# Returning the last expert's results to token order with one-hot matmuls on chip instead of a DRAM scatter

A Trainium2 kernel in raw Bass, reviewed for correctness before it was run.

## The reference

~~~python
import numpy as np
import jax
import jax.numpy as jnp
def _softmax(x, axis=-1):
    return jax.nn.softmax(x, axis=axis)
def _gelu(x):
    return jax.nn.gelu(x, approximate=True)
def _silu(x):
    return jax.nn.silu(x)
def _sigmoid(x):
    return jax.nn.sigmoid(x)
def _layernorm(x, axis=-1, eps=1e-05):
    m = jnp.mean(x, axis=axis, keepdims=True)
    v = jnp.var(x, axis=axis, keepdims=True)
    return (x - m) / jnp.sqrt(v + eps)
def _scatter_add(tgt, idx, src, axis=0):
    return tgt.at[idx].add(src)
def _segment_sum(src, seg, n):
    return jax.ops.segment_sum(src, seg, n)
kernel_name = 'mk_flamingo_gated_d1_seqx_r8_79acd5'
def setup_inputs(seed: int=0):
    np.random.seed(seed)
    _w = jnp.asarray
    def _rec_inputs():
        import jax
        import jax.numpy as jnp
        _rk = jax.random.key(seed)
        x = -0.0002928 + 1 * jax.random.normal(jax.random.fold_in(_rk, 1), (2, 512, 128), jnp.float32)
        _lenS = 512 - jax.random.randint(jax.random.fold_in(_rk, 7), (2,), 0, max(1, 512 // 4) + 1, jnp.int32)
        _lenS2 = 154 - jax.random.randint(jax.random.fold_in(_rk, 8), (2,), 0, max(1, 154 // 4) + 1, jnp.int32)
        _ctx_1024P = jax.random.normal(jax.random.fold_in(_rk, 11), (2, 16, 128), jnp.float32)
        _ctx_1024c = jax.random.dirichlet(jax.random.fold_in(_rk, 511), 0.3 * jnp.ones((16,), jnp.float32), (2, 154))
        _ctx_1024t = jnp.einsum('bsk,bkd->bsd', _ctx_1024c, _ctx_1024P)
        _ctx_1024t = _ctx_1024t * jax.lax.rsqrt(jnp.mean(jnp.square(_ctx_1024t)) + 1e-12) * 0.953939
        ctx_1024 = -1.39393e-06 + 0.999914 * (_ctx_1024t + 0.3 * jax.random.normal(jax.random.fold_in(_rk, 611), (2, 154, 128), jnp.float32))
        _g = jax.random.normal(jax.random.fold_in(_rk, 9001), (2, 1), jnp.float32)
        _g = jnp.sign(_g) * jnp.maximum(jnp.abs(_g), 1.0) + (_g == 0) * 1.0
        g_xattn = _g[0]
        g_ffn = _g[1]
        return (x, ctx_1024, g_xattn, g_ffn)
    x, ctx_1024, g_xattn, g_ffn = _rec_inputs()
    def _L0_xattn_setup():
        import jax, jax.numpy as jnp
        import numpy as np
        EMBED_DIM = 128
        NUM_HEADS = 16
        HEAD_DIM = EMBED_DIM // NUM_HEADS
        key = jax.random.key(seed)
        ks = jax.random.split(key, 7)
        B, S, E = (2, 256, EMBED_DIM)
        scale = 1.0 / np.sqrt(E)
        return {'query': jax.random.normal(ks[0], (B, S, E), dtype=jnp.float32), 'key': jax.random.normal(ks[1], (B, S, E), dtype=jnp.float32), 'value': jax.random.normal(ks[2], (B, S, E), dtype=jnp.float32), 'Wq': jax.random.normal(ks[3], (E, E), dtype=jnp.float32) * scale, 'Wk': jax.random.normal(ks[4], (E, E), dtype=jnp.float32) * scale, 'Wv': jax.random.normal(ks[5], (E, E), dtype=jnp.float32) * scale, 'Wo': jax.random.normal(ks[6], (E, E), dtype=jnp.float32) * scale}
    _L0_xattn_all = _L0_xattn_setup()
    _L0_xattn_in = {k: v for k, v in _L0_xattn_all.items() if k in ('Wq', 'Wk', 'Wv', 'Wo')}
    del _L0_xattn_all
    def _L0_ffn_setup():
        import jax, jax.numpy as jnp
        import numpy as np
        DIM = 128
        N_EXPERTS = 8
        TOPK = 2
        CAPACITY_FACTOR = 1.25
        B, S = (2, 256)
        def _moe(x, Wr, W1, b1, W2, b2):
            Bsz, Sl, D = x.shape
            E = Wr.shape[1]
            T = Bsz * Sl
            capacity = max(1, int(T * CAPACITY_FACTOR / E))
            xt = x.reshape(T, D)
            probs_full = jax.nn.softmax(xt @ Wr, axis=-1)
            topv, topi = jax.lax.top_k(probs_full, TOPK)
            topv = topv / jnp.sum(topv, axis=-1, keepdims=True)
            onehot = jax.nn.one_hot(topi, E, dtype=x.dtype)
            rank = jnp.cumsum(onehot, axis=0)
            keep = (rank <= capacity).astype(x.dtype) * onehot
            w = jnp.einsum('tk,tke->te', topv, keep)
            h = jax.nn.gelu(jnp.einsum('td,edf->etf', xt, W1) + b1[:, None, :], approximate=False)
            y = jnp.einsum('etf,efd->etd', h, W2) + b2[:, None, :]
            out = jnp.einsum('te,etd->td', w, y)
            return out.reshape(Bsz, Sl, D)
        key = jax.random.key(seed)
        ks = jax.random.split(key, 6)
        D, E, F = (DIM, N_EXPERTS, 4 * DIM)
        x = jax.random.normal(ks[0], (B, S, D), dtype=jnp.float32)
        Wr = jax.random.normal(ks[1], (D, E), dtype=jnp.float32) * (1.0 / np.sqrt(D))
        W1 = jax.random.normal(ks[2], (E, D, F), dtype=jnp.float32) * (1.0 / np.sqrt(D))
        b1 = jnp.zeros((E, F), dtype=jnp.float32)
        W2 = jax.random.normal(ks[3], (E, F, D), dtype=jnp.float32) * (1.0 / np.sqrt(F))
        b2 = jnp.zeros((E, D), dtype=jnp.float32)
        return {'x': x, 'Wr': Wr, 'W1': W1, 'b1': b1, 'W2': W2, 'b2': b2}
    _L0_ffn_all = _L0_ffn_setup()
    _L0_ffn_in = {k: v for k, v in _L0_ffn_all.items() if k in ('Wr', 'W1', 'b1', 'W2', 'b2')}
    del _L0_ffn_all
    return {'x': x, 'ctx_1024': ctx_1024, 'g_xattn': g_xattn, 'g_ffn': g_ffn, 'L0_xattn_Wq': _L0_xattn_in['Wq'], 'L0_xattn_Wk': _L0_xattn_in['Wk'], 'L0_xattn_Wv': _L0_xattn_in['Wv'], 'L0_xattn_Wo': _L0_xattn_in['Wo'], 'L0_ffn_Wr': _L0_ffn_in['Wr'], 'L0_ffn_W1': _L0_ffn_in['W1'], 'L0_ffn_b1': _L0_ffn_in['b1'], 'L0_ffn_W2': _L0_ffn_in['W2'], 'L0_ffn_b2': _L0_ffn_in['b2']}
def reference(x, ctx_1024, g_xattn, g_ffn, L0_xattn_Wq, L0_xattn_Wk, L0_xattn_Wv, L0_xattn_Wo, L0_ffn_Wr, L0_ffn_W1, L0_ffn_b1, L0_ffn_W2, L0_ffn_b2):
    import jax
    import jax.numpy as jnp
    def _L0_xattn_ref(query, key, value, Wq, Wk, Wv, Wo):
        import jax, jax.numpy as jnp
        import numpy as np
        EMBED_DIM = 128
        NUM_HEADS = 16
        HEAD_DIM = EMBED_DIM // NUM_HEADS
        B, Sq, E = query.shape
        Sk = key.shape[1]
        H, D = (NUM_HEADS, HEAD_DIM)
        def split_heads(x, S):
            return x.reshape(B, S, H, D).transpose(0, 2, 1, 3)
        Q = split_heads(query @ Wq.T, Sq)
        K = split_heads(key @ Wk.T, Sk)
        V = split_heads(value @ Wv.T, Sk)
        scores = jnp.einsum('bhqd,bhkd->bhqk', Q, K) / jnp.sqrt(jnp.float32(D))
        causal = jnp.tril(jnp.ones((Sq, Sk), dtype=bool))
        scores = jnp.where(causal[None, None, :, :], scores, -jnp.inf)
        attn = jax.nn.softmax(scores, axis=-1)
        attn = jnp.nan_to_num(attn, nan=0.0)
        out = jnp.einsum('bhqk,bhkd->bhqd', attn, V)
        out = out.transpose(0, 2, 1, 3).reshape(B, Sq, E)
        return out @ Wo.T
    def _L0_ffn_ref(x, Wr, W1, b1, W2, b2):
        import jax, jax.numpy as jnp
        import numpy as np
        DIM = 128
        N_EXPERTS = 8
        TOPK = 2
        CAPACITY_FACTOR = 1.25
        B, S = (2, 256)
        def _moe(x, Wr, W1, b1, W2, b2):
            Bsz, Sl, D = x.shape
            E = Wr.shape[1]
            T = Bsz * Sl
            capacity = max(1, int(T * CAPACITY_FACTOR / E))
            xt = x.reshape(T, D)
            probs_full = jax.nn.softmax(xt @ Wr, axis=-1)
            topv, topi = jax.lax.top_k(probs_full, TOPK)
            topv = topv / jnp.sum(topv, axis=-1, keepdims=True)
            onehot = jax.nn.one_hot(topi, E, dtype=x.dtype)
            rank = jnp.cumsum(onehot, axis=0)
            keep = (rank <= capacity).astype(x.dtype) * onehot
            w = jnp.einsum('tk,tke->te', topv, keep)
            h = jax.nn.gelu(jnp.einsum('td,edf->etf', xt, W1) + b1[:, None, :], approximate=False)
            y = jnp.einsum('etf,efd->etd', h, W2) + b2[:, None, :]
            out = jnp.einsum('te,etd->td', w, y)
            return out.reshape(Bsz, Sl, D)
        return _moe(x, Wr, W1, b1, W2, b2)
    x = x + jnp.tanh(g_xattn[0]) * _L0_xattn_ref(_layernorm(x, axis=-1), ctx_1024, ctx_1024, L0_xattn_Wq, L0_xattn_Wk, L0_xattn_Wv, L0_xattn_Wo)
    x = x + jnp.tanh(g_ffn[0]) * _L0_ffn_ref(_layernorm(x, axis=-1), L0_ffn_Wr, L0_ffn_W1, L0_ffn_b1, L0_ffn_W2, L0_ffn_b2)
    return x
_drawn_inputs = setup_inputs
def setup_inputs(seed=0):
    import zlib
    import numpy as np
    out = dict(_drawn_inputs(seed))
    spreads = {'L0_ffn_b1': (0.0, 0.1), 'L0_ffn_b2': (0.0, 0.1)}
    factors = {}
    for name, (base, spread) in spreads.items():
        noise = np.random.default_rng([zlib.crc32(name.encode()), seed]).standard_normal(out[name].shape)
        drawn = base * np.exp(spread * noise) if base else spread * noise
        out[name] = jnp.asarray(drawn.astype(out[name].dtype))
    for name, factor in factors.items():
        out[name] = (out[name] * factor).astype(out[name].dtype)
    return out
~~~

## The kernel before

This version passed the check below.

Parts that the change does not touch are left out, as marked.

~~~python
from contextlib import ExitStack
import concourse.bass as bass
from concourse import mybir
F32 = mybir.dt.float32
F32R = mybir.dt.float32r
BF16 = mybir.dt.bfloat16
F16 = mybir.dt.float16
U32 = mybir.dt.uint32
ALU = mybir.AluOpType
ACT = mybir.ActivationFunctionType
AX = mybir.AxisListType
P = 128
B, S, D = 2, 512, 128
C = 154
H, HD = 16, 8
T = B * S
NT = T // P
QT = S // P
C1 = C - P
CP = P + 32
Q1 = S - P
E, F = 8, 512
FC = F // P
TOPK = 2
CAP = max(1, int(T * 1.25 / E))
SLOTS = TOPK * CAP
ST = -(-SLOTS // P)
LAST = SLOTS - (ST - 1) * P
ROW = 132
SCALE = float(HD) ** -0.5
NEG = -1e30
EPS = 1e-5
FAR = 8192.0
NG = 4 * B
VW = 32
SPLIT_FIRST = 4
ON_CHIP = 2
PRODUCTS = ((0, 0), (0, 1), (1, 0))
# ... lines 39 to 42 left out
def build(nc, x, ctxT, gx, gf, wqT, wkT, wvT, woT, wr, w1, b1T, w2, b2T, out):
    with ExitStack() as stack:
        def sb(name, shape, dt=F32):
            return stack.enter_context(nc.sbuf_tensor(name, shape, dt))
        def psum(name, shape, dt=F32):
            return stack.enter_context(nc.psum_tensor(name, shape, dt))
        def sem(name):
            return stack.enter_context(nc.semaphore(name))
        slots = nc.dram_tensor("slots", (E * SLOTS, ROW), F32, kind="Internal").ap()
        results = nc.dram_tensor("results", (TOPK * T, D), F32, kind="Internal").ap()
        X = sb("X", [P, NT, D])
        CT = sb("CT", [P, B, P + 4 * 32])
        WQ, WK, WV, WO = (sb(n, [P, D]) for n in ("WQ", "WK", "WV", "WO"))
        WR = sb("WR", [P, E])
# ... lines 57 to 60 left out
        G = sb("G", [P, 2])
# ... lines 62 to 121 left out
        WOT = wo_wr[:, 0:D]
        WRC = wo_wr[:, D:D + E]
        WOR = sb("WOR", [P, E])
# ... lines 125 to 147 left out
        def sel(e, t):
            return sel_first[:, e, t, :] if t < QT else sel_last[:, e, t - QT, :]
        xsT = q_all[:, 0:2 * 2 * SLOTS].rearrange("p (t w s) -> p t w s", t=2, w=2)
        hT = late[:, 0:2 * FC * SLOTS].rearrange("p (t c s) -> p t c s", t=2, c=FC)
        hT_part = shared[:, 0:2 * 2 * FC * SLOTS].rearrange("p (t w c s) -> p t w c s", t=2, w=2, c=FC)
        w1_part = w1_all[:, :].rearrange("p (e w f) -> p e w f", e=E, w=2)
        w2_low = sb("w2_low", [P, SPLIT_FIRST, 2, FC, D], F32R)
        w2_high = q_pack_all[:, 0:(E - SPLIT_FIRST) * 2 * FC * D].rearrange(
            "p (e w c d) -> p e w c d", e=E - SPLIT_FIRST, w=2, c=FC)
        def gathered(e):
            return ((sc1, av)[e] if e < ON_CHIP else turn[e % 2])[:, 0:SLOTS]
        def w1_whole(e):
            return W1[:, e % 2] if e < SPLIT_FIRST else w_late[:, e - SPLIT_FIRST, 0]
        def w2_whole(e):
            return W2[:, e % 2] if e < SPLIT_FIRST else w_late[:, e - SPLIT_FIRST, 1].rearrange(
                "p (c d) -> p c d", c=FC)
        def w2_part(e):
            return w2_low[:, e] if e < SPLIT_FIRST else w2_high[:, e - SPLIT_FIRST]
        y = p1[:, :, :].rearrange("p t (n d) -> p t n d", d=D)
        gelu_first = sb("gelu_first", [P, 1])
        yT = sb("yT", [P, 2, ST * P])
        result_of = sb("result_of", [P, E, ST], U32)
        yk = xn_all[:, :].rearrange("p (n k d) -> p n k d", k=TOPK, n=NT)
        fin = X
        sc = psum("sc", [P, 4, 512])
        sc1 = psum("sc1", [P, 512])
        av = psum("av", [P, 512])
        turn = [psum(f"turn{n}", [P, 512]) for n in range(2)]
        x_in = [sem(f"x_in{b}") for b in range(B)]
        ctx_in, ctx_rep, wk_in, wv_in, wq_in, wo_in, small_in = (
            sem(n) for n in ("ctx_in", "ctx_rep", "wk_in", "wv_in", "wq_in", "wo_in", "small_in"))
        w_in = [sem(f"w_in{e}") for e in range(E)]
        pool_step = sem("pool_step")
        zero_ready = sem("zero_ready")
        consts1, consts2, consts3 = sem("consts1"), sem("consts2"), sem("consts3")
        laid = sem("laid")
        vec_step = sem("vec_step")
        var_ready, rstd_ready, xn_ready = sem("var_ready"), sem("rstd_ready"), sem("xn_ready")
        kv_ps, kT_ready, v_ready = (sem(n) for n in ("kv_ps", "kT_ready", "v_ready"))
        minus_ready, k_packed_ps, k_packed = sem("minus_ready"), sem("k_packed_ps"), sem("k_packed")
        q_packed_ps, q_packed = sem("q_packed_ps"), sem("q_packed")
        kT_split, kTr_first, kTr_ready, k_ready = sem("kT_split"), sem("kTr_first"), sem("kTr_ready"), sem("k_ready")
        xnT_ps, xnT_ready, q_ps, q_high, q_ready = (
            sem(n) for n in ("xnT_ps", "xnT_ready", "q_ps", "q_high", "q_ready"))
        turn_full, turn_free = sem("turn_full"), sem("turn_free")
        pack_ready = sem("pack_ready")
        sc_full, sc_free, pv_done = sem("sc_full"), sem("sc_free"), sem("pv_done")
        masked = sem("masked")
        oT_ready = sem("oT_ready")
        w_high, w_split, w_late_split = sem("w_high"), sem("w_split"), sem("w_late_split")
        upto_cleared = sem("upto_cleared")
        cleared, zeroed = sem("cleared"), sem("zeroed")
        gate_ready = sem("gate_ready")
        rows_ready = sem("rows_ready")
        onehot_ready, slot_ready = sem("onehot_ready"), sem("slot_ready")
        centre_ready, router_ready = sem("centre_ready"), sem("router_ready")
        diff_ready, ediff_ready = sem("diff_ready"), sem("ediff_ready")
        sent = sem("sent")
        shift_ready = sem("shift_ready")
        sel_ready, rows_high, rows_split = sem("sel_ready"), sem("rows_high"), sem("rows_split")
        xs_in = [sem(f"xs_in{e}") for e in range(E)]
        xsT_high = sem("xsT_high")
        xsT_ps, xsT_ready = sem("xsT_ps"), sem("xsT_ready")
        h_ps, h_ready, h_split = sem("h_ps"), sem("h_ready"), sem("h_split")
        yT_ps, yT_ready, y_ps, y_ready = sem("yT_ps"), sem("yT_ready"), sem("y_ps"), sem("y_ready")
        back = [sem(f"back{n}") for n in range(2)]
        padded, result_rows = sem("padded"), sem("result_rows")
        yk_in = [sem(f"yk_in{n}") for n in range(4)]
        weights_ready, second_ready = sem("weights_ready"), sem("second_ready")
        fin_ready, stored = sem("fin_ready"), sem("stored")
        x_d = x.rearrange("(n p) d -> p n d", p=P)
        out_d = out.rearrange("(n p) d -> p n d", p=P)
        res_d = results.rearrange("(n p k) d -> p n (k d)", p=P, k=TOPK)
        blocks = ((0, QT), (QT, NT))
        NPIECES = 4
        BESIDE = [(5, 0, 0), (6, 0, 2)]
        BEHIND = [(5, 0, 1), (6, 0, 3)]
        ROUTER = {2: "weights", 3: 0, 5: 1}
        maxima_todo = [(b, qt, *h) for b in range(B) for i in range(4) for qt in range(QT)
                       for h in groups_of_heads(qt) if h[0] // 4 == i]
        shares = (7, 8, 6, 6, 6, 5, 5, 1)
        maxima_first = maxima_todo[:shares[0]]
        FIRST_HEADS = 6
        def maxima_beside(g, n):
            todo = maxima_todo[sum(shares[:g + 1]):sum(shares[:g + 2])]
            cut = (0, 1, 2, 3, 4, 5, None) if g else (0, 1, 2, 4, 5, 6, None)
            return todo[cut[n]:cut[n + 1]]
        turns = shares[0] * ["maximum"] + [("pack", 0)]
        for g in range(NG + 2):
            turns += ["maximum" for n in (0, 1) for _ in maxima_beside(g, n)]
            turns += [("fold", g - 2)] if g >= 2 else []
            turns += ["maximum" for _ in maxima_beside(g, 2)]
            turns += ["after" for when, _, _ in BESIDE if when == g]
# ... lines 241 to 248 left out
        def _(sp):
            sp.dma_start(X[:, 0:QT, :], x_d[:, 0:QT, :]).then_inc(x_in[0], 16)
            sp.dma_start(CT[:, :, 0:C], ctxT[:, :, 0:C]).then_inc(ctx_in, 16)
            sp.dma_start(CT[:, :, C:CP], ctxT[:, :, 0:CP - C]).then_inc(ctx_in, 16)
            sp.dma_start(X[:, QT:NT, :], x_d[:, QT:NT, :]).then_inc(x_in[1], 16)
            sp.dma_start(WV[:, :], wvT).then_inc(wv_in, 16)
            sp.wait_ge(zero_ready, 1)
            sp.dma_start(slots.rearrange("(p n) r -> p n r", p=P),
                         slot0[:, :].unsqueeze(1).to_broadcast([P, E * SLOTS // P, ROW])).then_inc(laid, 16)
            sp.dma_start(results.rearrange("(p n) d -> p n d", p=P),
                         zeros[:, :].unsqueeze(1).to_broadcast([P, TOPK * T // P, D])).then_inc(laid, 16)
            sp.dma_start(G[:, 0:1], gx.partition_broadcast(P)).then_inc(small_in, 16)
            sp.dma_start(G[:, 1:2], gf.partition_broadcast(P)).then_inc(small_in, 16)
            sp.dma_start(WR[:, :], wr).then_inc(small_in, 16)
            sp.dma_start(B1[:, :, :], b1T).then_inc(small_in, 16)
            sp.dma_start(WO[:, :], woT).then_inc(wo_in, 16)
            sp.dma_start(B2[:, :], b2T).then_inc(wo_in, 16)
            for e in range(E):
                if 2 <= e < SPLIT_FIRST:
                    sp.wait_ge(w_split, e - 1)
                if e == SPLIT_FIRST:
                    sp.wait_ge(pv_done, NG - 1)
                if e == SPLIT_FIRST + 2:
                    sp.wait_ge(pv_done, NG)
                sp.dma_start(w1_whole(e), w1[e]).then_inc(w_in[e], 16)
                sp.dma_start(w2_whole(e), w2[e].rearrange("(c p) d -> p c d", p=P)).then_inc(w_in[e], 16)
            sp.wait_ge(sent, 16 * NT * TOPK)
            sp.wait_ge(xsT_ps, ON_CHIP)
            for e in (ON_CHIP, *range(ON_CHIP), *range(ON_CHIP + 1, E)):
                r = slice(0, ROW) if e >= ON_CHIP else slice(D, ROW)
                full = slots[e * SLOTS:e * SLOTS + (ST - 1) * P, r].rearrange("(n p) r -> p n r", p=P)
                sp.dma_start(xs[:, e, 0:ST - 1, r], full).then_inc(xs_in[e], 16)
                sp.dma_start(xs[0:LAST, e, ST - 1, r],
                             slots[e * SLOTS + (ST - 1) * P:(e + 1) * SLOTS, r]).then_inc(xs_in[e], 16)
            for n in range(2):
                sp.wait_ge(back[n], 16 * E // 2 * ST)
            n = NT // NPIECES
            for c in range(NPIECES):
                sp.dma_start(yk[:, n * c:n * c + n].rearrange("p n k d -> p n (k d)"),
                             res_d[:, n * c:n * c + n, :]).then_inc(yk_in[c], 16)
            for c in range(NPIECES):
                sp.wait_ge(fin_ready, c + 1)
                sp.dma_start(out_d[:, n * c:n * c + n, :], fin[:, n * c:n * c + n, :]).then_inc(stored, 16)
            sp.wait_ge(stored, 16 * NPIECES)
        @block.gpsimd
        def _(pool):
            steps = [0]
            def step(ins):
                steps[0] += 1
                ins.then_inc(pool_step, 1)
                pool.wait_ge(pool_step, steps[0])
            pool.memset(zeros[:, :], 0.0)
            step(pool.memset(slot0[:, :], 0.0))
            step(pool.memset(slot0[:, D:D + 1], FAR))
            pool.memset(half[:, :], -0.5).then_inc(zero_ready, 1)
            pool.memset(identf[:, :], 0.0)
            step(pool.memset(head_mask[:, :, :], 1.0))
            step(pool.affine_select(out=identf[:, :], in_=identf[:, :], compare_op=ALU.not_equal, fill=1.0,
                                    base=0, pattern=[[-1, P]], channel_multiplier=1))
            step(pool.affine_select(out=head_mask[:, :, :], in_=head_mask[:, :, :], compare_op=ALU.is_ge,
                                    fill=0.0, base=0, pattern=[[-HD, 4], [-32, 4]], channel_multiplier=1))
            pool.affine_select(out=head_mask[:, :, :], in_=head_mask[:, :, :], compare_op=ALU.is_ge,
                               fill=0.0, base=HD - 1, pattern=[[HD, 4], [32, 4]],
                               channel_multiplier=-1).then_inc(consts1, 1)
            step(pool.memset(minus_raw[:, :, :], 0.0))
            step(pool.affine_select(out=minus_raw[:, :, :], in_=minus_raw[:, :, :], compare_op=ALU.not_equal,
# ... lines 315 to 340 left out
            def keys_for_max(b, h0):
                pool.tensor_tensor(kTr[:, b, h0:H],
                                   kT_part[:, 0, b, 0:C].unsqueeze(1).to_broadcast([P, H - h0, C]),
                                   head_mask[:, :, :].rearrange("p i j -> p (i j)")[:, h0:H].unsqueeze(2)
                                   .to_broadcast([P, H - h0, C]), ALU.mult).then_inc(kTr_ready, 1)
            pool.wait_ge(kT_split, 1)
            keys_for_max(0, FIRST_HEADS)
# ... lines 348 to 363 left out
            for b in range(B):
                pool.tensor_tensor(k1[:, b], k_pack[:, :, b, P:CP].unsqueeze(2).to_broadcast([P, 4, 4, 32]),
                                   block_mask[:, :].unsqueeze(1).unsqueeze(3).to_broadcast([P, 4, 4, 32]),
                                   ALU.mult).then_inc(k_ready, 1)
            pool.memset(upto[:, :], 1.0).then_inc(upto_cleared, 1)
            keys_for_max(1, 0)
# ... lines 370 to 382 left out
            pool.iota(rows[:, :, D], pattern=[[TOPK * P, NT]], base=0, channel_multiplier=TOPK,
                      allow_small_or_imprecise_dtypes=True).then_inc(consts3, 1)
            def split_weights(n):
                e = n // 2
# ... lines 387 to 390 left out
                if n % 2:
                    last.then_inc(w_split, 1)
            def later_keys(g):
                pool.wait_ge(sc_free, 3 * g + 2)
                m = p0[:, g % 2, :, 0:P]
                pool.affine_select(out=m, in_=m, compare_op=ALU.is_ge, fill=0.0, base=0,
                                   pattern=[[0, 4], [1, P]], channel_multiplier=-1).then_inc(masked, 1)
            def send(k, t):
                pool.wait_ge(slot_ready, k + 1)
                pool.wait_ge(rows_ready, 1 if k == 0 else 2 + t - QT)
                for c in range(TOPK * t, TOPK * t + TOPK):
                    nc.gpsimd.indirect_dma_start(
                        out=slots, out_offset=bass.IndirectOffsetOnAxis(ap=slot_of[:, c:c + 1], axis=0),
                        in_=rows[:, t, :], in_offset=None,
                        bounds_check=E * SLOTS - 1, oob_is_err=False).then_inc(sent, 16)
            for g in range(NG):
                if g == NG - 1:
                    root(blocks[0], 3)
                    pool.wait_ge(laid, 32)
                    pool.wait_ge(consts3, 2)
                    send(0, 0)
                later_keys(g)
                if g < SPLIT_FIRST:
                    split_weights(2 * g)
                    split_weights(2 * g + 1)
            for t in range(1, QT):
                send(0, t)
            root(blocks[1], 4)
            for t in range(QT, NT):
                send(1, t)
            for e in range(E):
                pool.wait_ge(result_rows, 2 * e + 2)
                pool.wait_ge(y_ready, e + 1)
                for n in range(ST):
                    m = P if n < ST - 1 else LAST
                    nc.gpsimd.indirect_dma_start(
                        out=results, out_offset=bass.IndirectOffsetOnAxis(ap=result_of[0:m, e, n:n + 1], axis=0),
                        in_=y[0:m, e % 2, n, :], in_offset=None,
                        bounds_check=TOPK * T - 1, oob_is_err=False).then_inc(back[e % 2], 16)
        @block.scalar
        def _(act):
            act.dma_start(WK[:, :], wkT).then_inc(wk_in, 16)
            act.dma_start(WQ[:, :], wqT).then_inc(wq_in, 16)
            def clear(dst, n):
                return act.activation(dst, zeros[:, :].unsqueeze(1).to_broadcast([P, n, D]), ACT.Copy)
            act.wait_ge(zero_ready, 1)
            clear(v_all[:, :], 2 * B * H * VW // D).then_inc(zeroed, 1)
            clear(top[:, :, :, :].rearrange("p t h d -> p (t h d)"), QT * H * 4 * HD // D).then_inc(zeroed, 1)
            act.wait_ge(kv_ps, 1)
            act.activation(kT[:, :, :], sc1[:, 0:B * CP], ACT.Copy).then_inc(kT_ready, 1)
            def turned_rows(b):
                act.wait_ge(xnT_ps, b + 1)
                act.activation(xnT[:, b, :], sc[:, b, :], ACT.Copy).then_inc(xnT_ready, 1)
            def high_queries(b):
                act.wait_ge(q_ps, b + 1)
                act.activation(qT[:, 0, b, :], (sc[:, 2, :], sc1[:, :])[b], ACT.Copy).then_inc(q_high, 1)
            turned_rows(0)
            high_queries(0)
# ... lines 449 to 519 left out
            def high_rows(e):
                act.wait_ge(xsT_ps, e + 1)
                if e >= 2:
                    act.wait_ge(h_ps, FC * (e - 1))
                act.activation(xsT[:, e % 2, 0, :], gathered(e), ACT.Copy).then_inc(xsT_high, 1)
            def add_bias(e):
# ... lines 526 to 532 left out
            def hidden(e):
                if e >= 2:
                    act.wait_ge(h_split, 2 * e - 2)
                for c in range(FC):
                    act.wait_ge(h_ps, FC * e + c + 1)
                    act.activation(hT[:, e % 2, c, :], sc[:, c, 0:SLOTS], ACT.Gelu,
                                   bias=B1[:, e, c:c + 1]).then_inc(h_ready, 1)
            for e in range(ON_CHIP):
                high_rows(e)
# ... lines 542 to 552 left out
            n = NT // NPIECES
            act.wait_ge(weights_ready, 1)
            for c in range(NPIECES):
                act.wait_ge(yk_in[c], 16)
                for t in range(n * c, n * c + n):
                    last = act.activation(yk[:, t, 1, :], yk[:, t, 1, :], ACT.Copy, scale=weight[:, t, 1:2])
                last.then_inc(second_ready, 1)
        @block.tensor
        def _(pe):
            uses, full = [0], [0]
            occupied = [None, None]
            def bank(reader=None):
                n = uses[0] % 2
                uses[0] += 1
# ... lines 567 to 640 left out
            def last_scores(g):
# ... lines 642 to 646 left out
                pe.matmul(sc1[:, 0:32], identb[:, :], mask_k1[:, :], start=False, stop=True,
                          skip_group_check=True).then_inc(sc_full, 1)
            def values(g):
                b, i = divmod(g, 4)
# ... lines 651 to 657 left out
            def last_values(g):
                b, i = divmod(g, 4)
                pe.matmul(av[:, P:S], v1[:, b, i].rearrange("p j d -> p (j d)"), p1[:, g % 2, :],
                          start=False, stop=True, skip_group_check=True).then_inc(pv_done, 1)
            def fold_parts(g):
                pe.wait_ge(oT_ready, g + 1)
# ... lines 664 to 812 left out
            def gather_on_chip(e, k):
                ps = gathered(e)
                pe.wait_ge(rows_split, k + 1)
                pe.wait_ge(sel_ready, 1 if k == 0 else e + 2)
                if k == 0:
                    pe.wait_ge(sc_free, 3 * NG)
# ... lines 819 to 834 left out
            def gather(e):
                ps = turn[e % 2]
                pe.wait_ge(xs_in[e], 32)
                if e < ON_CHIP + 2:
                    pe.wait_ge(turn_free, full[0])
# ... lines 840 to 845 left out
            def up(e):
                if e < SPLIT_FIRST:
                    pe.wait_ge(w_split, e + 1)
                else:
                    pe.wait_ge(w_late_split, e - SPLIT_FIRST + 1)
                pe.wait_ge(xsT_ready, e + 1)
                if e == 0:
                    pe.wait_ge(sc_free, 3 * NG)
                for c in range(FC):
                    if e:
                        pe.wait_ge(h_ready, FC * (e - 1) + c + 1)
                    for wp, xp in PRODUCTS:
                        mm = pe.matmul(sc[:, c, 0:SLOTS], w1_part[:, e, wp, c * P:c * P + P],
                                       xsT[:, e % 2, xp, :], start=(wp == xp == 0), stop=(wp == 1))
                    mm.then_inc(h_ps, 1)
            def down(e, chunks=range(FC)):
                ps = (sc1, av)[e % 2][:, 0:SLOTS]
                if e >= 2:
                    pe.wait_ge(y_ready, e - 1)
                for c in chunks:
                    if c % 2 == 0:
# ... lines 867 to 879 left out
            gather_on_chip(0, 1)
            up(0)
            gather_on_chip(1, 1)
            down(0, range(FC // 2))
            up(1)
            down(0, range(FC // 2, FC))
            turn_results(0)
            down(1)
            gather(ON_CHIP)
            turn_results(1)
            for e in range(ON_CHIP, E):
                if e + 1 < E:
                    gather(e + 1)
                up(e)
                if e >= ON_CHIP + 2:
                    turn_results(e - 2)
                if e > ON_CHIP:
                    down(e - 1)
            turn_results(E - 2)
            down(E - 1)
            turn_results(E - 1)
        @block.vector
        def _(dve):
            steps, uses, banks, norms = [0], [0], [0], [0]
            def step(ins):
                steps[0] += 1
                ins.then_inc(vec_step, 1)
                dve.wait_ge(vec_step, steps[0])
            def bank():
                uses[0] += 1
                dve.wait_ge(turn_full, uses[0])
                banks[0] += 1
                return turn[(banks[0] - 1) % 2]
            def pass_bank():
                banks[0] += 1
            def statistics(tiles, src):
                for t in range(*tiles):
                    last = dve.bn_stats(stats[:, t, :], src[:, t, :])
                step(last)
                for t in range(*tiles):
                    last = dve.bn_aggr(mean_var[:, t, :], stats[:, t, :])
                step(last)
                v = mean_var[:, slice(*tiles), 1]
                dve.tensor_scalar(v, v, EPS, None, ALU.add).then_inc(var_ready, 1)
            def layernorm(tiles, src, dst, ready):
                norms[0] += 1
                dve.wait_ge(rstd_ready, norms[0])
                for t in range(*tiles):
                    last = dve.tensor_scalar(dst[:, t, 0:D], src[:, t, :], mean_var[:, t, 0:1],
                                             rstd[:, t:t + 1], ALU.subtract, ALU.mult)
                last.then_inc(ready, 1)
            def maxima(todo):
                for b, qt, h0, nh, keys in todo:
                    ps = bank()
                    dve.tensor_reduce(top[:, qt, h0:h0 + nh, 3 * HD],
                                      ps[:, 0:nh * keys].rearrange("p (h k) -> p h k", h=nh),
                                      AX.X, ALU.max).then_inc(turn_free, 1)
            def normalise(g):
                ps = bank()[:, :].rearrange("p (t j d) -> p t j d", t=QT, j=4)
                step(dve.reciprocal(inv[:, g], ps[:, :, :, HD]))
                dve.tensor_tensor(attn[:, :, g % 4], ps[:, :, :, 0:HD],
                                  inv[:, g].unsqueeze(3).to_broadcast([P, QT, 4, HD]),
                                  ALU.mult).then_inc(turn_free, 1)
            def copy_turned(dst, k):
                t0, t1 = blocks[k]
# ... lines 945 to 947 left out
            def router(part):
# ... lines 949 to 952 left out
                else:
# ... lines 954 to 956 left out
                    dve.tensor_tensor(given[:, tiles, :], ps[:, 0:QT * E].rearrange("p (t e) -> p t e", e=E),
                                      std[:, tiles].unsqueeze(2).to_broadcast([P, QT, E]),
                                      ALU.mult).then_inc(turn_free, 1)
                    dve.wait_ge(turn_free, uses[0])
                dve.sem_inc(router_ready, 1)
            def add_attention(k):
                tiles = slice(*blocks[k])
                ps = bank()
                dve.scalar_tensor_tensor(x1[:, tiles, :].rearrange("p t d -> p (t d)"),
                                         ps[:, 0:(tiles.stop - tiles.start) * D], gate[:, 0:1],
                                         X[:, tiles, :].rearrange("p t d -> p (t d)"),
                                         ALU.mult, ALU.add).then_inc(turn_free, 1)
            def residual(k):
                add_attention(k)
                dve.wait_ge(turn_free, uses[0])
                statistics(blocks[k], x1)
            def row_logits(k):
# ... lines 974 to 976 left out
                dve.scalar_tensor_tensor(logits[:, t0:t1, :], ps[:, 0:(t1 - t0) * E].rearrange("p (t e) -> p t e", e=E),
                                         gate[:, 0:1], given[:, t0:t1, :], ALU.mult, ALU.add).then_inc(turn_free, 1)
                dve.wait_ge(turn_free, uses[0])
            def largest(k):
# ... lines 981 to 990 left out
            def mark(k):
# ... lines 992 to 994 left out
                dve.tensor_tensor(onehot[:, t0:t1].rearrange("p t k e -> p (t k) e"),
                                  expert_no[:, :].unsqueeze(1).to_broadcast([P, n * TOPK, E]),
                                  chosen[:, t0:t1, :].rearrange("p t k -> p (t k)").unsqueeze(2)
                                  .to_broadcast([P, n * TOPK, E]), ALU.is_equal).then_inc(onehot_ready, 1)
                dve.tensor_tensor(diff[:, t0:t1], best[:, t0:t1, 1], best[:, t0:t1, 0], ALU.subtract)
            def places_of_experts(k):
# ... lines 1001 to 1016 left out
            def choose_and_add(k):
# ... lines 1018 to 1030 left out
                v = mean_var[:, slice(*blocks[k]), 1]
                dve.tensor_scalar(v, v, EPS, None, ALU.add).then_inc(var_ready, 1)
                places_of_experts(k)
            def select_rows(k, experts):
# ... lines 1035 to 1037 left out
                for t in range(t0, t1):
                    for c in range(TOPK):
                        last = dve.tensor_scalar(part[:, :, t - t0, c * CAP:c * CAP + CAP], place_no[:, experts],
                                                 float(c * CAP), slot_f[:, TOPK * t + c:TOPK * t + c + 1],
                                                 ALU.add, ALU.is_equal)
                last.then_inc(sel_ready, 1)
            def low_of_rows(k):
                tiles = slice(*blocks[k])
# ... lines 1046 to 1048 left out
            def scale_difference(k):
                tiles = slice(*blocks[k])
                dve.tensor_tensor(diff[:, tiles], diff[:, tiles], rstd[:, tiles], ALU.mult).then_inc(diff_ready, 1)
            def place(k):
                t0, t1 = blocks[k]
                cols = slice(TOPK * t0, TOPK * t1)
                ps = bank()
                dve.tensor_tensor(picked[:, cols, :],
                                  ps[:, 0:(t1 - t0) * TOPK * E].rearrange("p (c e) -> p c e", e=E),
                                  onehot[:, t0:t1].rearrange("p t k e -> p (t k) e"),
                                  ALU.mult).then_inc(turn_free, 1)
                dve.wait_ge(turn_free, uses[0])
                step(dve.tensor_reduce(rank[:, cols], picked[:, cols, :], AX.X, ALU.add))
# ... lines 1062 to 1064 left out
                dve.tensor_tensor(slot_of[:, cols], first[:, cols], over[:, cols],
                                  ALU.add).then_inc(slot_ready, 1)
            dve.memset(pack_k_raw, 0.0)
            dve.memset(pack_q_raw, 0.0).then_inc(cleared, 1)
# ... lines 1069 to 1073 left out
            dve.wait_ge(consts2, 1)
            dve.tensor_reduce(minus_one[:, :], minus_raw[:, :, :], AX.XY, ALU.add).then_inc(minus_ready, 1)
            dve.wait_ge(kT_ready, 1)
            step(dve.tensor_copy(kT_part[:, 0], kT[:, :, :]))
            dve.tensor_tensor(kT_part[:, 1], kT[:, :, :], kT_part[:, 0], ALU.subtract).then_inc(kT_split, 1)
            dve.tensor_tensor(kTr[:, 0, 0:FIRST_HEADS],
                              kT_part[:, 0, 0, 0:C].unsqueeze(1).to_broadcast([P, FIRST_HEADS, C]),
                              head_mask[:, :, :].rearrange("p i j -> p (i j)")[:, 0:FIRST_HEADS].unsqueeze(2)
                              .to_broadcast([P, FIRST_HEADS, C]), ALU.mult).then_inc(kTr_first, 1)
            layernorm((QT, NT), X, xn, xn_ready)
            def low_queries(b):
# ... lines 1085 to 1101 left out
            for g in range(NG + 2):
# ... lines 1103 to 1122 left out
                if g == 1:
                    dve.wait_ge(rstd_ready, 2)
                    dve.tensor_tensor(std[:, :], mean_var[:, :, 1], rstd[:, :], ALU.mult)
                    dve.tensor_scalar(centre[:, :], identf[:, :], -1.0 / D, None, ALU.add).then_inc(centre_ready, 1)
                    dve.wait_ge(centre_ready, 1)
                if g in ROUTER:
# ... lines 1129 to 1135 left out
            dve.scalar_tensor_tensor(shift[:, last_tiles], mean_var[:, last_tiles, 0], -1.0, rstd[:, last_tiles],
                                     ALU.mult, ALU.mult).then_inc(shift_ready, 1)
            select_rows(1, slice(0, 1))
            scale_difference(1)
            low_of_rows(1)
            def mix():
                dve.wait_ge(ediff_ready, len(blocks))
                step(dve.tensor_scalar(weight[:, :, 1], ediff[:, :], 1.0, None, ALU.add))
                step(dve.reciprocal(diff[:, :], weight[:, :, 1]))
                step(dve.tensor_scalar(weight[:, :, 0], diff[:, :], gate[:, 1:2], None, ALU.mult))
                dve.tensor_tensor(weight[:, :, 1], weight[:, :, 0], ediff[:, :], ALU.mult).then_inc(weights_ready, 1)
            def low_rows(e):
                dve.wait_ge(xsT_high, e + 1)
                dve.tensor_tensor(xsT[:, e % 2, 1, :], gathered(e), xsT[:, e % 2, 0, :],
                                  ALU.subtract).then_inc(xsT_ready, 1)
            def results_out(e):
                dve.wait_ge(y_ps, e + 1)
                if e >= 2:
                    dve.wait_ge(back[e % 2], 16 * ST * (e // 2))
                dve.tensor_copy(y[:, e % 2, :, :], (sc1, av)[e % 2][:, 0:ST * D]
                                .rearrange("p (n d) -> p n d", d=D)).then_inc(y_ready, 1)
            def split_hidden(e, chunks=range(0, FC, 2)):
                t = e % 2
                if e >= 2:
                    dve.wait_ge(yT_ps, e - 1)
                for c in chunks:
                    dve.wait_ge(h_ready, FC * e + c + 2)
                    h = hT[:, t, c:c + 2, :]
                    step(dve.tensor_copy(hT_part[:, t, 0, c:c + 2, 0:SLOTS], h))
                    dve.tensor_tensor(hT_part[:, t, 1, c:c + 2, 0:SLOTS], h, hT_part[:, t, 0, c:c + 2, 0:SLOTS],
                                      ALU.subtract).then_inc(h_split, 1)
            dve.memset(yT[:, :, SLOTS:ST * P], 0.0).then_inc(padded, 1)
            def low_weights(e):
                dve.wait_ge(w_high, e - SPLIT_FIRST + 1)
                dve.tensor_tensor(w1_part[:, e, 1], w1_whole(e), w1_part[:, e, 0], ALU.subtract)
                dve.tensor_tensor(w2_part(e)[:, 1], w2_whole(e), w2_part(e)[:, 0],
                                  ALU.subtract).then_inc(w_late_split, 1)
            def rows_of_results(e):
                dve.wait_ge(xs_in[e], 32)
                dve.tensor_tensor(result_of[:, e, 0:ST - 1], xs[:, e, 0:ST - 1, D], choice_row[:, 0:ST - 1],
                                  ALU.add).then_inc(result_rows, 1)
                dve.tensor_tensor(result_of[0:LAST, e, ST - 1:ST], xs[0:LAST, e, ST - 1, D:D + 1],
                                  choice_row[0:LAST, ST - 1:ST], ALU.add).then_inc(result_rows, 1)
            low_rows(0)
            select_rows(1, slice(1, 2))
            split_hidden(0, (0,))
            low_rows(1)
            split_hidden(0, (2,))
            split_hidden(1)
            mix()
            results_out(0)
            low_weights(SPLIT_FIRST)
            results_out(1)
            low_rows(ON_CHIP)
            for e in range(ON_CHIP):
                rows_of_results(e)
            low_weights(SPLIT_FIRST + 1)
            for e in range(ON_CHIP, E):
                if e + 1 < E:
                    low_rows(e + 1)
                if e >= ON_CHIP + 2:
                    results_out(e - 2)
                split_hidden(e)
                rows_of_results(e)
                if e < SPLIT_FIRST:
                    low_weights(e + SPLIT_FIRST - ON_CHIP + 2)
            results_out(E - 2)
            results_out(E - 1)
            n = NT // NPIECES
            for c in range(NPIECES):
                tiles = slice(n * c, n * c + n)
                dve.wait_ge(yk_in[c], 16)
                for t in range(n * c, n * c + n):
                    last = dve.scalar_tensor_tensor(fin[:, t, :], yk[:, t, 0, :], weight[:, t, 0:1],
                                                    x1[:, t, :], ALU.mult, ALU.add)
                step(last)
                dve.wait_ge(second_ready, c + 1)
                dve.tensor_tensor(fin[:, tiles, :], fin[:, tiles, :], yk[:, tiles, 1, :],
                                  ALU.add).then_inc(fin_ready, 1)
def kernel(x, ctx_1024, g_xattn, g_ffn, L0_xattn_Wq, L0_xattn_Wk, L0_xattn_Wv, L0_xattn_Wo,
           L0_ffn_Wr, L0_ffn_W1, L0_ffn_b1, L0_ffn_W2, L0_ffn_b2):
    import numpy as np
    from concourse import bacc
    from concourse.bass_utils import run_bass_kernel_spmd
    woT = np.transpose(np.reshape(L0_xattn_Wo, (D, 4, 4, HD)), (2, 1, 3, 0)).reshape(D, D)
    arrays = {
        "x": np.reshape(x, (T, D)),
        "ctxT": np.transpose(ctx_1024, (2, 0, 1)),
        "gx": g_xattn,
        "gf": g_ffn,
# ... lines 1226 to 1237 left out
    for name, a in arrays.items():
        arrays[name] = a = np.ascontiguousarray(a)
        args.append(nc.dram_tensor(name, a.shape, mybir.dt.from_np(a.dtype), kind="ExternalInput").ap())
    out = nc.dram_tensor("out", (T, D), F32, kind="ExternalOutput").ap()
# ... lines 1242 to 1245 left out
~~~

## The change

The last expert's output rows no longer go to DRAM by indirect DMA and back again, which shortens the tail of the kernel. The Vector engine builds one-hot rows from the token numbers stored in the last expert's slots. TensorE multiplies those rows by the expert's results to put them back in token order in PSUM. The Vector engine then adds them to `x1`, scaled by the mixing weight of whichever choice picked that expert, and the other seven experts still use the scatter.

~~~diff
--- before.py
+++ after.py
@@ -168,8 +168,13 @@
         yT = sb("yT", [P, 2, ST * P])
         result_of = sb("result_of", [P, E, ST], U32)
         yk = xn_all[:, :].rearrange("p (n k d) -> p n k d", k=TOPK, n=NT)
         fin = X
+        tok_no = W1[:, :, :].rearrange("p e f -> p (e f)")
+        hot = p0_all[:, 0:ST * T].rearrange("p (n t) -> p n t", n=ST)
+        tok_of = sb("tok_of", [P, ST])
+        last_pick = sb("last_pick", [P, NT, TOPK])
+        last_weight = sb("last_weight", [P, NT])
         sc = psum("sc", [P, 4, 512])
         sc1 = psum("sc1", [P, 512])
         av = psum("av", [P, 512])
         turn = [psum(f"turn{n}", [P, 512]) for n in range(2)]
@@ -213,8 +218,9 @@
         back = [sem(f"back{n}") for n in range(2)]
         padded, result_rows = sem("padded"), sem("result_rows")
         yk_in = [sem(f"yk_in{n}") for n in range(4)]
         weights_ready, second_ready = sem("weights_ready"), sem("second_ready")
+        tok_ready, hot_ready, last_ps = sem("tok_ready"), sem("hot_ready"), sem("last_ps")
         fin_ready, stored = sem("fin_ready"), sem("stored")
         x_d = x.rearrange("(n p) d -> p n d", p=P)
         out_d = out.rearrange("(n p) d -> p n d", p=P)
         res_d = results.rearrange("(n p k) d -> p n (k d)", p=P, k=TOPK)
@@ -280,9 +286,9 @@
                 sp.dma_start(xs[:, e, 0:ST - 1, r], full).then_inc(xs_in[e], 16)
                 sp.dma_start(xs[0:LAST, e, ST - 1, r],
                              slots[e * SLOTS + (ST - 1) * P:(e + 1) * SLOTS, r]).then_inc(xs_in[e], 16)
             for n in range(2):
-                sp.wait_ge(back[n], 16 * E // 2 * ST)
+                sp.wait_ge(back[n], 16 * ST * len(range(n, E - 1, 2)))
             n = NT // NPIECES
             for c in range(NPIECES):
                 sp.dma_start(yk[:, n * c:n * c + n].rearrange("p n k d -> p n (k d)"),
                              res_d[:, n * c:n * c + n, :]).then_inc(yk_in[c], 16)
@@ -412,14 +418,17 @@
                 later_keys(g)
                 if g < SPLIT_FIRST:
                     split_weights(2 * g)
                     split_weights(2 * g + 1)
+                if g == SPLIT_FIRST:
+                    pool.iota(tok_no, pattern=[[1, T]], base=0, channel_multiplier=0,
+                              allow_small_or_imprecise_dtypes=True).then_inc(tok_ready, 1)
             for t in range(1, QT):
                 send(0, t)
             root(blocks[1], 4)
             for t in range(QT, NT):
                 send(1, t)
-            for e in range(E):
+            for e in range(E - 1):
                 pool.wait_ge(result_rows, 2 * e + 2)
                 pool.wait_ge(y_ready, e + 1)
                 for n in range(ST):
                     m = P if n < ST - 1 else LAST
@@ -897,8 +906,19 @@
                     down(e - 1)
             turn_results(E - 2)
             down(E - 1)
             turn_results(E - 1)
+            pe.wait_ge(hot_ready, ST)
+            pe.wait_ge(y_ready, E)
+            pe.wait_ge(h_ready, FC * E)
+            for t in range(NT):
+                for n in range(ST):
+                    m = P if n < ST - 1 else LAST
+                    mm = pe.matmul(sc[:, t // QT, t % QT * P:t % QT * P + P], hot[0:m, n, t * P:t * P + P],
+                                   y[0:m, (E - 1) % 2, n, :], start=(t % QT == n == 0), stop=(n == ST - 1),
+                                   skip_group_check=True)
+                if t % 2:
+                    mm.then_inc(last_ps, 1)
         @block.vector
         def _(dve):
             steps, uses, banks, norms = [0], [0], [0], [0]
             def step(ins):
@@ -1175,15 +1195,37 @@
                 dve.tensor_tensor(result_of[:, e, 0:ST - 1], xs[:, e, 0:ST - 1, D], choice_row[:, 0:ST - 1],
                                   ALU.add).then_inc(result_rows, 1)
                 dve.tensor_tensor(result_of[0:LAST, e, ST - 1:ST], xs[0:LAST, e, ST - 1, D:D + 1],
                                   choice_row[0:LAST, ST - 1:ST], ALU.add).then_inc(result_rows, 1)
+            def tokens_of_last(n):
+                m = P if n < ST - 1 else LAST
+                if n == 0:
+                    dve.wait_ge(tok_ready, 1)
+                    dve.wait_ge(xs_in[E - 1], 32)
+                    dve.tensor_scalar(tok_of[:, 0:ST - 1], xs[:, E - 1, 0:ST - 1, D], 1.0 / TOPK, None, ALU.mult)
+                    step(dve.tensor_scalar(tok_of[0:LAST, ST - 1:ST], xs[0:LAST, E - 1, ST - 1, D:D + 1], 1.0 / TOPK,
+                                           None, ALU.mult))
+                dve.tensor_scalar(hot[0:m, n, :], tok_no[0:m], tok_of[0:m, n:n + 1], None,
+                                  ALU.is_equal).then_inc(hot_ready, 1)
+            def mix_of_last():
+                dve.wait_ge(weights_ready, 1)
+                step(dve.tensor_tensor(last_pick[:, :, :], onehot[:, :, :, E - 1], weight[:, :, :], ALU.mult))
+                dve.tensor_reduce(last_weight[:, :], last_pick[:, :, :], AX.X, ALU.add)
+            def add_last(c):
+                n = NT // NPIECES
+                dve.wait_ge(last_ps, c + 1)
+                for t in range(n * c, n * c + n):
+                    last = dve.scalar_tensor_tensor(x1[:, t, :], sc[:, t // QT, t % QT * P:t % QT * P + P],
+                                                    last_weight[:, t:t + 1], x1[:, t, :], ALU.mult, ALU.add)
+                return last
             low_rows(0)
             select_rows(1, slice(1, 2))
             split_hidden(0, (0,))
             low_rows(1)
             split_hidden(0, (2,))
             split_hidden(1)
             mix()
+            mix_of_last()
             results_out(0)
             low_weights(SPLIT_FIRST)
             results_out(1)
             low_rows(ON_CHIP)
@@ -1195,13 +1237,19 @@
                     low_rows(e + 1)
                 if e >= ON_CHIP + 2:
                     results_out(e - 2)
                 split_hidden(e)
-                rows_of_results(e)
+                if e < E - 1:
+                    rows_of_results(e)
+                if SPLIT_FIRST <= e < SPLIT_FIRST + ST:
+                    tokens_of_last(e - SPLIT_FIRST)
                 if e < SPLIT_FIRST:
                     low_weights(e + SPLIT_FIRST - ON_CHIP + 2)
             results_out(E - 2)
             results_out(E - 1)
+            for c in range(NPIECES):
+                last = add_last(c)
+            step(last)
             n = NT // NPIECES
             for c in range(NPIECES):
                 tiles = slice(n * c, n * c + n)
                 dve.wait_ge(yk_in[c], 16)
~~~

## The check

The check is the build for the chip, then a run in the instruction-level simulator with its race detector on. The run must end, and the outputs must be finite and agree with the reference within bounds. The ways it can end:

A. it passes
B. a data race: two accesses to the same memory (SBUF, PSUM or DRAM) that nothing orders, a PSUM bank conflict among them
C. a semaphore race: a wait that different increments can meet, or an increment or clear that is not ordered with a wait and can change what the wait sees
D. deadlock or hang: instructions wait on each other for ever, whether the build finds the cycle, the simulator stops, or the run times out
E. NaN or inf turns up in an output or on the way
F. wrong values: finite, but they differ from the reference by more than the check allows
G. a read of memory that was never written or still holds another tile's data, or an access out of bounds
H. the build refuses the kernel: no space, an operand or instruction that the hardware rules do not allow, or a check of the builder such as low-precision accumulation
I. the chip stops the program with an error

## The review, before the run

With the constants worked out, CAP = 160, SLOTS = 320, ST = 3, LAST = 64, NT = 8, QT = 4 and E - 1 = 7.

**Least trusted: the PSUM banks of the new matmuls.** The output is `sc[:, t // QT, t % QT * P:t % QT * P + P]`. Tiles t = 0..3 therefore share bank 0 of `sc`, and t = 4..7 share bank 1.

PE signals after every odd t (`if t % 2: mm.then_inc(last_ps, 1)`). `add_last(c)` waits `last_ps >= c + 1` and reads tiles 2c and 2c + 1.
- At c = 0 the Vector engine reads columns 0..255 of bank 0. PE runs straight on with six matmuls for t = 2, 3 into columns 256..511 of the same bank.
- At c = 2 the same happens in bank 1 with t = 4, 5 against t = 6, 7.

Nothing orders these pairs, because PE waits on nothing inside the loop. The Vector engine is already parked at `dve.wait_ge(last_ps, c + 1)`, since `results_out(E - 1)` is what released PE. The overlap is real.

The bytes are disjoint, but the Trainium skill's PSUM page sets the rule by bank and 32-partition quadrant: a TensorE write and a VectorE read there at once collide, even in disjoint columns. All 128 partitions are involved. Elsewhere the visible code fills a bank, signals, then reads it. `up` signals per chunk, but each chunk has its own bank.

**Accumulation bits: safe.** `start=(t % QT == n == 0)` fires at t = 0 and t = 4 only. Each clears its bank on all quadrants, so later tiles overwrite at n = 0 and add at n = 1, 2.

**Earlier users of `sc`: safe.** `pe.wait_ge(h_ready, FC * E)` is 32, the count after the last gelu read.

**`hot` over `p0_all`: probably safe.** The `pv_done` waits of NG - 1 and NG before the late loads suggest `w_late` lies there, 1024 elements per expert. All `low_weights` calls, the last for expert 7 at e = 3, precede `tokens_of_last(0)` at e = 4. Each waits on `w_high`, and `split_hidden` steps come between.

**`tok_no` over `W1`: safe as far as shown.** `W1` holds 2 * 512 = 1024 elements, which equals T. Experts 0..3 are split on Pool by g = 3, and the iota runs at g = 4. The Vector engine waits for `tok_ready`.

**Counts: safe.**
- `back[0]` receives e = 0, 2, 4, 6, which is 192. `back[1]` receives e = 1, 3, 5, which is 144. Both equal `16 * ST * len(range(n, E - 1, 2))`.
- `results_out(7)` waits `back[1] >= 144`, which is met.
- `result_rows` reaches 14, and Pool's last wait is 2 * 6 + 2 = 14.
- `hot_ready` reaches 3 from e = 4, 5, 6. `last_ps` reaches 4. `y_ready` reaches 8.

**Deadlock: none found.** The `xs_in[7]` loads depend on nothing after e = 4.

**Indices: safe.** The iota in `rows[:, :, D]` is 2(128t + p), so half of it is the token number, matching `x1[p, t]`. Empty slots hold 8192, giving 4096, which matches no token. Dropped tokens have no slot, and their `hot` columns are zero. Result rows that are not scattered keep the zeros laid earlier.

**Partial tile: safe.** Only 64 rows of `hot[:, 2]` are written, and only `hot[0:m]` and `y[0:m]` are read at m = 64.

**Weights: safe.** Top-2 experts are distinct, so the sum over k picks one weight, with the gate already inside. `last_weight` is followed by several `step` waits before use. `step(last)` orders `x1` before `fin`.

**Not visible.** The dtypes of `p0_all` and `p1` must suit one matmul, and `onehot` must not be overlaid. The added SBUF is 27 words per partition.

Chances: A 0.24, B 0.62, C 0.01, D 0.02, E 0.01, F 0.03, G 0.02, H 0.04, I 0.01.

Forecast: B

## The result

The version failed with a data race.

~~~text
PsumBankConflict: PSUM bank conflict (core 0): DVE READ(sc) and the earlier PE WRITE(sc) both use PSUM bank 0, partitions 0-31, and nothing orders them: the earlier instruction is PE instruction #598 and engine DVE is only synchronized with PE instructions through #593. Two engines may not access one 2048-byte PSUM bank within the same 32-partition quadrant at the same time, reads included and whether or not their bytes overlap (here partitions 0-127 on PE and 0-127 on DVE): the bank is one single-ported RAM per partition and the hardware does not arbitrate. On trn2 the NEFF runs to completion and NRT reports TRAINIUM_NC_ERROR_TYPE_PSUM_COLLISION (NRT_EXEC_COMPLETED_WITH_ERR, code 1004), a colliding read can return corrupted data and a colliding Activation or DVE write is mostly dropped; measured for every pairing of a PE write, an Activation read or write and a DVE read or write in one block, clean across quadrants and across banks. Order the two with a semaphore wait, or put them on different banks. (neuron-cc's scheduler fences such pairs, in a pass concourse does not run; Tile serializes the accesses to each PSUM bank.)
Prior Instruction I-1596 :  PE Matmult out=[dt.float32@sc_set+384:[[2048, 128], [1, 128]]] in=[dt.float32@p1_set+512:[[768, 128], [1, 128]], dt.float32@p0_all_set+1408:[[4096, 128], [1, 128]]] start_tensor_calc=False stop_tensor_calc=False tile_size=(128, 128) tile_position=(0, 0) 
Current Instruction I-2098 : DVE TensorScalarPtr wait:S[last_ps]>=1 out=[dt.float32@X_set:[[1024, 128], [1, 128]]] in=[dt.float32@sc_set:[[2048, 128], [1, 128]], dt.float32@last_weight_set:[[8, 128], [1, 1]], dt.float32@X_set:[[1024, 128], [1, 128]]] op0=AluOpType.mult reverse0=False op1=AluOpType.add reverse1=False apply_transpose=False is_tensor_scalar_addr=False is_scalar_tensor_tensor=True is_tensor_tensor_scan=False negate_second_output=False 
Prior Instruction Traceback:
  File 
~~~

## The repair

A later version passed the same check. Against the failing version:

~~~diff
--- before.py
+++ after.py
@@ -907,20 +907,20 @@
             turn_results(E - 2)
             down(E - 1)
             turn_results(E - 1)
             pe.wait_ge(hot_ready, ST)
             pe.wait_ge(y_ready, E)
             pe.wait_ge(h_ready, FC * E)
             for t in range(NT):
                 for n in range(ST):
                     m = P if n < ST - 1 else LAST
-                    mm = pe.matmul(sc[:, t // QT, t % QT * P:t % QT * P + P], hot[0:m, n, t * P:t * P + P],
-                                   y[0:m, (E - 1) % 2, n, :], start=(t % QT == n == 0), stop=(n == ST - 1),
+                    mm = pe.matmul(sc[:, t // 2, t % 2 * P:t % 2 * P + P], hot[0:m, n, t * P:t * P + P],
+                                   y[0:m, (E - 1) % 2, n, :], start=(t % 2 == n == 0), stop=(n == ST - 1),
                                    skip_group_check=True)
                 if t % 2:
                     mm.then_inc(last_ps, 1)
         @block.vector
         def _(dve):
             steps, uses, banks, norms = [0], [0], [0], [0]
             def step(ins):
                 steps[0] += 1
                 ins.then_inc(vec_step, 1)
@@ -1208,19 +1208,19 @@
                                   ALU.is_equal).then_inc(hot_ready, 1)
             def mix_of_last():
                 dve.wait_ge(weights_ready, 1)
                 step(dve.tensor_tensor(last_pick[:, :, :], onehot[:, :, :, E - 1], weight[:, :, :], ALU.mult))
                 dve.tensor_reduce(last_weight[:, :], last_pick[:, :, :], AX.X, ALU.add)
             def add_last(c):
                 n = NT // NPIECES
                 dve.wait_ge(last_ps, c + 1)
                 for t in range(n * c, n * c + n):
-                    last = dve.scalar_tensor_tensor(x1[:, t, :], sc[:, t // QT, t % QT * P:t % QT * P + P],
+                    last = dve.scalar_tensor_tensor(x1[:, t, :], sc[:, t // 2, t % 2 * P:t % 2 * P + P],
                                                     last_weight[:, t:t + 1], x1[:, t, :], ALU.mult, ALU.add)
                 return last
             low_rows(0)
             select_rows(1, slice(1, 2))
             split_hidden(0, (0,))
             low_rows(1)
             split_hidden(0, (2,))
             split_hidden(1)
             mix()
~~~

## Which parts matter

Each of these was run through the same check:

- only the part of the repair at lines 916 to 917 (from `mm = pe.matmul(sc[:, t // QT, t % QT * P:t % QT * P + P], hot[0:m, n, `) of the failing version: gave wrong values ("output 0 (2, 512, 128): relative error 7.097e+28 (under 2e-2 is asked for); farthest at (0, 506, 123): 7.886607411971701e+29 for 0.1142137199640274")
- only the part of the repair at lines 1217 to 1217 (from `last = dve.scalar_tensor_tensor(x1[:, t, :], sc[:, t // QT, t % QT * P`) of the failing version: failed with a data race, as before

## Why

**The fault.** The one-hot matmuls write to `sc[:, t // QT, t % QT * P:t % QT * P + P]` with QT = 4. Tiles t = 0..3 therefore fill all 512 columns of PSUM bank 0, and t = 4..7 fill bank 1.

PE signals after each odd tile (`if t % 2:` / `mm.then_inc(last_ps, 1)`). `add_last(c)` waits only for `dve.wait_ge(last_ps, c + 1)` and then reads tiles 2c and 2c + 1. The signal covers half a bank, but the hazard covers the whole bank.

**The message, counted out.** The DVE instruction carries `wait:S[last_ps]>=1` and reads `sc_set` at offset 0, so it is t = 0 in `add_last(0)`.

The PE write goes to `sc_set+384`, which is column 3 * 128 and so t = 3. Its `p0_all_set+1408` is 1 * 1024 + 3 * 128, and its `p1_set+512` is 384 + 1 * 128. Both give n = 1.

The first `last_ps` increment sits on t = 1, n = 2. From there t = 2 has three matmuls, then t = 3 has n = 0 and n = 1, which makes five further on. That is the gap between #593, through which DVE is synchronized, and #598. PE waits on nothing inside the loop, so #594 to #599 are all unordered with DVE's reads at c = 0. The bytes are disjoint (columns 0..255 against 256..511), but both use bank 0 and all 128 partitions.

By the same arithmetic, c = 2 would meet t = 6, 7 in bank 1. The printed message shows only the bank 0 pair, and it does not settle why #598 is named rather than #594.

**The repair.** Both sides now use `t // 2` and `t % 2 * P`, so each signalled pair of tiles has its own bank, 0 to 3 of `sc`. Once PE signals a pair it never writes that bank again in this loop. This is a cure and not a silencing, because the two engines no longer meet in a bank. The existing `pe.wait_ge(h_ready, FC * E)` already covers the earlier readers of all four banks.

**What the partial runs decide.**
- The PE side alone (lines 916 to 917) removes the race but gives wrong values. `add_last` still looks for t = 2, 3 in columns 256..511 of bank 0, where this loop no longer writes. The farthest element, (0, 506, 123), is tile 506 // 128 = 3, read from column 384 + 123 = 507. `up` writes only columns 0..319, so that word is older still. Its size, about 7.9e29, fits a leftover of `NEG = -1e30` times a negative weight, but the run does not prove that origin.
- The DVE side alone (line 1217) races as before, since PE still writes four tiles to bank 0.

So the PE lines remove the conflict, and the DVE line keeps the reader on the same layout. Both are needed.

The new `start=(t % 2 == n == 0)` was run only together with the address. By the PSUM rules it is needed: under the old condition t = 2 would add onto `up`'s data in bank 1, whose bits are set. That split was not run.

Waiting for a full bank, with `last_ps` at least `2 * (c // 2) + 2` in `add_last`, should also order the pair at the price of less overlap. Not run.

The token numbers, `hot`, `tok_no`, `mix_of_last` and the `back` counts are unchanged in the version that passes, so they have no part in the failure.

## On a chip

Yes, if the two streams overlap in time: the Trainium skill's PSUM page reports that a TensorE write against a VectorE read in one bank and quadrant raised `PSUM_COLLISION` (status 1004) even at disjoint columns, and that colliding reads mostly return wrong data. Here those reads go into `x1` and so into the output. This kernel was not run on a chip, so how often the accesses would meet is not shown.

## The review in hindsight

The review was right, and it named the pair that the tool reports. The deciding step was to set the signal's grain against the bank's: "Tiles t = 0..3 therefore share bank 0 of `sc`", while PE signals every odd tile and "runs straight on with six matmuls for t = 2, 3". It then refused to let disjoint columns excuse the overlap and applied the rule by bank and quadrant.

Two points it left open are now closed. The tool message shows `sc`, `p1` and `p0_all` all as float32 in the matmul, which answers its doubt about dtypes. The repaired version passes with `hot` still over `p0_all` and `tok_no` over `W1`, which bears out "probably safe" and "safe as far as shown". No step of the review is contradicted by a run.

## What to carry to other kernels

When a producer on TensorE signals in pieces so that another engine can start early, compare the piece with the PSUM bank: if a later piece goes to the same bank and quadrant and nothing orders it after the read, the two can collide, however disjoint the columns are. Give each signalled piece its own bank, or hold the reader until the bank is complete, and in either case check that the next write to that bank waits for the read. When a PSUM layout moves, recheck the writer's address, its `start` condition and the reader's address together; here moving only the writer cleared the race and gave wrong values.
